# A change to a kernel

A Trainium2 kernel in raw Bass. Each change is traced through the code before it is run; then its result is given, and at the end why.

## The reference

~~~python
import numpy as np
import jax
import jax.numpy as jnp
def _softmax(x, axis=-1):
    return jax.nn.softmax(x, axis=axis)
def _gelu(x):
    return jax.nn.gelu(x, approximate=True)
def _silu(x):
    return jax.nn.silu(x)
def _sigmoid(x):
    return jax.nn.sigmoid(x)
def _layernorm(x, axis=-1, eps=1e-05):
    m = jnp.mean(x, axis=axis, keepdims=True)
    v = jnp.var(x, axis=axis, keepdims=True)
    return (x - m) / jnp.sqrt(v + eps)
def _scatter_add(tgt, idx, src, axis=0):
    return tgt.at[idx].add(src)
def _segment_sum(src, seg, n):
    return jax.ops.segment_sum(src, seg, n)
kernel_name = 'mk_sandwich_d1_jaxref_r8_b0f2b5'
def setup_inputs(seed: int=0):
    np.random.seed(seed)
    _w = jnp.asarray
    def _L0_attn_setup():
        import jax, jax.numpy as jnp
        import numpy as np
        D_MODEL = 256
        N_HEADS = 32
        N_KV_HEADS = 8
        HEAD_DIM = D_MODEL // N_HEADS
        N_GROUPS = N_HEADS // N_KV_HEADS
        THETA = 10000.0
        def _rope_tables(T, dim):
            inv_freq = 1.0 / THETA ** (jnp.arange(0, dim, 2, dtype=jnp.float32) / dim)
            t = jnp.arange(T, dtype=jnp.float32)
            freqs = jnp.outer(t, inv_freq)
            return (jnp.cos(freqs), jnp.sin(freqs))
        def _apply_rope(x, cos, sin):
            half = x.shape[-1] // 2
            x1, x2 = (x[..., :half], x[..., half:])
            c = cos[None, None, :, :]
            s = sin[None, None, :, :]
            return jnp.concatenate([x1 * c - x2 * s, x2 * c + x1 * s], axis=-1)
        key = jax.random.key(seed)
        ks = jax.random.split(key, 6)
        b, T = (2, 256)
        d = D_MODEL
        dkv = N_KV_HEADS * HEAD_DIM
        sc = 1.0 / np.sqrt(d)
        x = jax.random.normal(ks[0], (b, T, d), dtype=jnp.float32)
        Wq = jax.random.normal(ks[1], (d, d), dtype=jnp.float32) * sc
        Wk = jax.random.normal(ks[2], (d, dkv), dtype=jnp.float32) * sc
        Wv = jax.random.normal(ks[3], (d, dkv), dtype=jnp.float32) * sc
        Wo = jax.random.normal(ks[4], (d, d), dtype=jnp.float32) * sc
        b_out = jax.random.normal(ks[5], (d,), dtype=jnp.float32) * 0.01
        return {'x': x, 'Wq': Wq, 'Wk': Wk, 'Wv': Wv, 'Wo': Wo, 'b_out': b_out}
    _L0_attn_in = _L0_attn_setup()
    def _L0_ffn_setup():
        import jax, jax.numpy as jnp
        import numpy as np
        E, TOPK, H, I, NSH = (8, 2, 256, 640, 2)
        B, S = (2, 128)
        key = jax.random.key(seed)
        ks = jax.random.split(key, 8)
        sc = 0.02
        return {'x': jax.random.normal(ks[0], (B, S, H), dtype=jnp.float32), 'w_router': jax.random.normal(ks[1], (E, H), dtype=jnp.float32), 'wg': jax.random.normal(ks[2], (E, I, H), dtype=jnp.float32) * sc, 'wu': jax.random.normal(ks[3], (E, I, H), dtype=jnp.float32) * sc, 'wd': jax.random.normal(ks[4], (E, H, I), dtype=jnp.float32) * sc, 'sg': jax.random.normal(ks[5], (NSH, I, H), dtype=jnp.float32) * sc, 'su': jax.random.normal(ks[6], (NSH, I, H), dtype=jnp.float32) * sc, 'sd': jax.random.normal(ks[7], (NSH, H, I), dtype=jnp.float32) * sc}
    _L0_ffn_in = _L0_ffn_setup()
    _d = {'L0_attn_x': _L0_attn_in['x'], 'L0_attn_Wq': _L0_attn_in['Wq'], 'L0_attn_Wk': _L0_attn_in['Wk'], 'L0_attn_Wv': _L0_attn_in['Wv'], 'L0_attn_Wo': _L0_attn_in['Wo'], 'L0_attn_b_out': _L0_attn_in['b_out'], 'L0_ffn_w_router': _L0_ffn_in['w_router'], 'L0_ffn_wg': _L0_ffn_in['wg'], 'L0_ffn_wu': _L0_ffn_in['wu'], 'L0_ffn_wd': _L0_ffn_in['wd'], 'L0_ffn_sg': _L0_ffn_in['sg'], 'L0_ffn_su': _L0_ffn_in['su'], 'L0_ffn_sd': _L0_ffn_in['sd']}
    _x0 = _d['L0_attn_x']
    _d['L0_attn_x'] = jax.random.normal(jax.random.fold_in(jax.random.key(seed), 1), (8, 256, 256), dtype=_x0.dtype)
    del _x0
    return _d
def reference(L0_attn_x, L0_attn_Wq, L0_attn_Wk, L0_attn_Wv, L0_attn_Wo, L0_attn_b_out, L0_ffn_w_router, L0_ffn_wg, L0_ffn_wu, L0_ffn_wd, L0_ffn_sg, L0_ffn_su, L0_ffn_sd):
    def _L0_attn_ref(x, Wq, Wk, Wv, Wo, b_out):
        import jax, jax.numpy as jnp
        import numpy as np
        D_MODEL = 256
        N_HEADS = 32
        N_KV_HEADS = 8
        HEAD_DIM = D_MODEL // N_HEADS
        N_GROUPS = N_HEADS // N_KV_HEADS
        THETA = 10000.0
        def _rope_tables(T, dim):
            inv_freq = 1.0 / THETA ** (jnp.arange(0, dim, 2, dtype=jnp.float32) / dim)
            t = jnp.arange(T, dtype=jnp.float32)
            freqs = jnp.outer(t, inv_freq)
            return (jnp.cos(freqs), jnp.sin(freqs))
        def _apply_rope(x, cos, sin):
            half = x.shape[-1] // 2
            x1, x2 = (x[..., :half], x[..., half:])
            c = cos[None, None, :, :]
            s = sin[None, None, :, :]
            return jnp.concatenate([x1 * c - x2 * s, x2 * c + x1 * s], axis=-1)
        b, T, d = x.shape
        hd = HEAD_DIM
        q = (x @ Wq).reshape(b, T, N_HEADS, hd).transpose(0, 2, 1, 3)
        k = (x @ Wk).reshape(b, T, N_KV_HEADS, hd).transpose(0, 2, 1, 3)
        v = (x @ Wv).reshape(b, T, N_KV_HEADS, hd).transpose(0, 2, 1, 3)
        cos, sin = _rope_tables(T, hd)
        q = _apply_rope(q, cos, sin)
        k = _apply_rope(k, cos, sin)
        qg = q.reshape(b, N_KV_HEADS, N_GROUPS, T, hd)
        scores = jnp.einsum('bkgtd,bksd->bkgts', qg, k) / jnp.sqrt(jnp.asarray(hd, x.dtype))
        causal = jnp.tril(jnp.ones((T, T), dtype=bool))
        scores = jnp.where(causal[None, None, None, :, :], scores, jnp.asarray(-jnp.inf, x.dtype))
        attn = jax.nn.softmax(scores, axis=-1)
        ctx = jnp.einsum('bkgts,bksd->bkgtd', attn, v)
        ctx = ctx.reshape(b, N_HEADS, T, hd).transpose(0, 2, 1, 3).reshape(b, T, d)
        return ctx @ Wo + b_out
    def _L0_ffn_ref(x, w_router, wg, wu, wd, sg, su, sd):
        import jax, jax.numpy as jnp
        import numpy as np
        E, TOPK, H, I, NSH = (8, 2, 256, 640, 2)
        B, S = (2, 128)
        b, s, h = x.shape
        xt = x.reshape(-1, h)
        T = xt.shape[0]
        logits = jnp.einsum('th,eh->te', xt.astype(jnp.float32), w_router.astype(jnp.float32))
        scores = jax.nn.sigmoid(logits)
        topk_w, topk_i = jax.lax.top_k(scores, TOPK)
        topk_w = topk_w / jnp.sum(topk_w, axis=-1, keepdims=True)
        comb = jnp.zeros((T, E), dtype=xt.dtype)
        comb = comb.at[jnp.arange(T)[:, None], topk_i].add(topk_w.astype(xt.dtype))
        gate = jax.nn.silu(jnp.einsum('th,eih->tei', xt, wg))
        up = jnp.einsum('th,eih->tei', xt, wu)
        expert_out = jnp.einsum('tei,ehi->teh', gate * up, wd)
        out = jnp.einsum('te,teh->th', comb, expert_out)
        sgate = jax.nn.silu(jnp.einsum('th,jih->tji', xt, sg))
        sup = jnp.einsum('th,jih->tji', xt, su)
        out = out + jnp.einsum('tji,jhi->th', sgate * sup, sd)
        return out.reshape(b, s, h)
    x = L0_attn_x
    x = x + _layernorm(_L0_attn_ref(_layernorm(x, axis=-1), L0_attn_Wq, L0_attn_Wk, L0_attn_Wv, L0_attn_Wo, L0_attn_b_out), axis=-1)
    x = x + _layernorm(_L0_ffn_ref(_layernorm(x, axis=-1), L0_ffn_w_router, L0_ffn_wg, L0_ffn_wu, L0_ffn_wd, L0_ffn_sg, L0_ffn_su, L0_ffn_sd), axis=-1)
    return x
_drawn_inputs = setup_inputs
def setup_inputs(seed=0):
    import zlib
    import numpy as np
    out = dict(_drawn_inputs(seed))
    spreads = {}
    factors = {}
    for name, (base, spread) in spreads.items():
        noise = np.random.default_rng([zlib.crc32(name.encode()), seed]).standard_normal(out[name].shape)
        drawn = base * np.exp(spread * noise) if base else spread * noise
        out[name] = jnp.asarray(drawn.astype(out[name].dtype))
    for name, factor in factors.items():
        out[name] = (out[name] * factor).astype(out[name].dtype)
    return out
~~~

## The kernel

This version passes the check below. Parts that the changes do not touch are left out, as marked.

~~~python
from contextlib import ExitStack
import concourse.bass as bass
from concourse import mybir
# ... lines 4 to 9 stand in the diff
AXX = mybir.AxisListType.X
P = 128
NB = 8
NT = 16
NG = 8
NE = 8
IC = 5
TG = 4
SUB = (2 * NT * P + NE * (P - 1)) // P
WIDE = (SUB - NE + 1) // 2
SLIM = SUB - 2 * WIDE
UNITS = [u for _, u in sorted([((2 * k + 1) / (2 * WIDE), (2 * k, 2)) for k in range(WIDE)] +
                              [((2 * j + 1) / (2 * SLIM), (2 * WIDE + j, 1)) for j in range(SLIM)])]
NK = len(UNITS)
# ... lines 24 to 27 left out
LAST = len(CHUNKS)
# ... lines 29 to 63 left out
def first_of(q):
    return [c[0] for c in CHUNKS].index(q)
# ... lines 66 to 73 left out
def splits():
    at, first = [0], {}
# ... lines 76 to 80 left out
    for q in range(1, NK + 2):
        for m in range(IC):
            use = first.get((q, m), LAST + m)
# ... lines 84 to 95 left out
def plan():
# ... lines 97 to 100 left out
    halves, turns, turned, pairs, divided = [], [], [], [], []
# ... lines 102 to 217 left out
def banks(stages):
    use, after, lates, pair, count, ring, crossed = {}, {}, {}, {}, [0] * 8, [3, 4, 5, 6], 0
    for s in stages:
        if s[0] == "ring":
            ring = list(s[1])
        elif s[0] in ("mean", "f_qkv", "early", "late", "turn", "back", "b_turn", "b_out", "b_turn2", "b_route"):
# ... lines 224 to 232 left out
            else:
                count[b] += 1
                use[s] = (b, count[b])
                after[s] = wide
        elif s[0] == "up" and not DENSE <= s[1] < LAST:
            b = 2 * (s[1] % 2)
            for m in range(2):
                count[b + m] += 1
                use["up", s[1], m] = (b + m, count[b + m])
        elif s[0] == "up":
# ... lines 243 to 249 stand in the diff
            use[s] = (b, count[b])
        elif s[0] == "down" and CHUNKS[s[1]][1] == 0:
            for b in (4 + sequence(s[1]) % 2,) if DENSE <= s[1] < LAST else (4, 5):
                count[b] += 1
                use["down", s[1], b] = (b, count[b])
    return use, after, lates
class Waits:
    def __init__(self, eng):
        self.eng, self.known = eng, {}
    def wait_ge(self, sem, value):
        if value > self.known.get(sem, 0):
            self.eng.wait_ge(sem, value)
            self.known[sem] = value
def build(nc, x, xt, wqkv, wo, bout, wr, wsh, wa, wb, wc, rope, cf32, cbf, crf, out):
    ctx = ExitStack()
    with ctx:
        def sem(name):
            return ctx.enter_context(nc.semaphore(name))
        def sb(name, shape, dt, stack=ctx):
            return stack.enter_context(nc.sbuf_tensor(name, shape, dt))
        PS = ctx.enter_context(nc.psum_tensor("PS", [P, 4096], F32))
        def bank(b, lo=0, hi=512):
            return PS[:, 512 * b + lo:512 * b + hi]
        X1 = sb("X1", [P, NT, 256], F32)
        first = ExitStack()
        XT = sb("XT", [P, 2, NT * P], F32, first)
        first.close()
        XH = sb("XH", [P, 2, NT * P], F32R)
        XL = sb("XL", [P, 2, NT * P], F32R)
        RAW0 = sb("RAW0", [P, 3840], F32)
        BN = sb("BN", [P, 51, 6], F32)
        MV = sb("MV", [P, 51, 2], F32)
# ... lines 282 to 298 stand in the diff
        behind = ExitStack()
        CTX = sb("CTX", [P, 2, 2, 256], F32, behind)
        CTT = sb("CTT", [P, 2, 256], F32, behind)
        YY = sb("YY", [P, 2, 256], F32, behind)
# ... lines 303 to 308 left out
        EW = sb("EW", [P, NT, 2 * NE], F32, behind)
        behind.close()
        RAW1 = sb("RAW1", [P, 3840], F32)
        sb("rest", [P, 320], F32)
        att = ExitStack()
# ... lines 314 to 368 left out
        SL = sb("SL", [P, NT, NE], F32)
        EQ = sb("EQ", [P, NT, NE], F32)
# ... lines 371 to 375 left out
        LOF = sb("LOF", [P, 2, 2 * NT], F32)
        IDS = sb("IDS", [P, 2 * SUB], F32)
        XIDX = sb("XIDX", [P, SUB], U32)
# ... lines 379 to 389 stand in the diff
        d_x = [sem(f"d_x{b}") for b in range(NB)]
        d_q, d_k = ([sem(f"d_{n}{T}") for T in range(2)] for n in "qk")
        d_nm = [sem(f"d_nm{a}") for a in range(2)]
        d_cf, d_wq, d_rp, d_cb, d_wo, d_bo, d_wr, d_cr, d_out = (
            sem(n) for n in ("d_cf", "d_wq", "d_rp", "d_cb", "d_wo", "d_bo", "d_wr", "d_cr", "d_out"))
        d_raw = [[sem(f"d_raw{r}{k}") for k in range(3)] for r in range(2)]
        d_sh = [sem(f"d_sh{k}") for k in range(3)]
        d_xn, d_xg, d_ys = ([sem(f"{n}{k}") for k in range(2)] for n in ("d_xn", "d_xg", "d_ys"))
        d_yg = [sem(f"d_yg{i}") for i in range(NT)]
        picked = [sem(f"picked{k}") for k in range(2)]
        dn4, l_acc, o_z = sem("dn4"), sem("l_acc"), sem("o_z")
        zero, bare = sem("zero"), sem("bare")
        wo_s, wo_c, d_b3 = sem("wo_s"), sem("wo_c"), sem("d_b3")
        f_st, f_mv, f_ve, f_rs = (sem(n) for n in ("f_st", "f_mv", "f_ve", "f_rs"))
        d_xt = [sem(f"d_xt{b}") for b in range(NB)]
        centred = sem("centred")
        b_y, b_ve, b_rs, b_x1 = (sem(n) for n in ("b_y", "b_ve", "b_rs", "b_x1"))
        c_st, c_mv, c_ve, c_rs, c_x2, c_xh, c_nb = (sem(n) for n in ("c_st", "c_mv", "c_ve", "c_rs", "c_x2", "c_xh", "c_nb"))
        o_st, o_mv, o_ve, o_rs, o_n, o_y = (sem(n) for n in ("o_st", "o_mv", "o_ve", "o_rs", "o_n", "o_y"))
        r_a, r_r = sem("r_a"), sem("r_r")
        q_1, q_2, q_3, q_4 = (sem(f"q_{k}") for k in range(1, 5))
        k_1, k_2, k_3, k_4, k_5 = (sem(f"k_{k}") for k in range(1, 6))
# ... lines 412 to 417 stand in the diff
        stages = plan()
        use, after, lates = banks(stages)
        def parts_of(i):
# ... lines 421 to 437 left out
        def gathered(k):
            return 16 * sum(UNITS[j][1] for j in range(k % 2, k + 1, 2))
        def mixed(e, c):
            if 0 <= c:
                b, k = use["up", c, 1] if dense(c) else use["up", c]
                e.wait_ge(free[b], k)
# ... lines 444 to 451 left out
        def read(e, key):
            if key in use:
                b, k = use[key]
                e.wait_ge(free[b], k)
        def made(e, key):
            if key in use:
                b, k = use[key]
                e.wait_ge(full[b], k)
        block = ctx.enter_context(nc.Block())
        @block.tensor
        def _(eng):
# ... lines 463 to 465 left out
            def take(key):
                b, k = use[key]
                e.wait_ge(free[b], k - 1)
                e.wait_ge(n_m, after.get(key, 0))
                return b
            def half_turn(key, src, idn):
# ... lines 472 to 474 left out
                t.then_inc(full[c], 1)
# ... lines 476 to 480 left out
            def tops(k, c, a):
                for j in range(2):
                    at = 256 * j + 128 * a
# ... lines 484 to 490 left out
            def early(k):
# ... lines 492 to 494 left out
                if k < LEAD:
                    tops(k, c, 0).then_inc(top0, 1)
                    e.wait_ge(top0, k + 1)
                    tops(k, c, 1).then_inc(full[c], 1)
            def pass2(n):
# ... lines 500 to 513 left out
                if k < 64:
                    e.wait_ge(top0, k + 1)
                    tops(k, c, 1).then_inc(full[c], 1)
            def late(k):
# ... lines 518 to 520 left out
                e.wait_ge(free[c], f0)
                e.wait_ge(free[c + 1], f1)
# ... lines 523 to 530 left out
            def weigh(n):
# ... lines 532 to 538 left out
                for kb in range(2):
                    for r in range(4):
                        j, a = r // 2, r % 2
                        at = 1024 + 256 * a + 128 * j if kb else 512 * a + 256 * j
# ... lines 543 to 547 left out
            def up(c):
# ... lines 549 to 553 left out
                if dense(c):
                    tg = (c if c < DENSE else c - LAST) // IC
                    for t in range(4):
                        read(e, ("b_turn2", 4 * tg + t))
                    for m in range(2):
                        o = bank(take(("up", c, m)))
                        k6 = 0
                        for k in range(2):
                            at = 768 * ic + 256 * k + 128 * m
                            xh = XH[:, k, 512 * tg:512 * tg + 512]
                            xl = XL[:, k, 512 * tg:512 * tg + 512]
                            for l, r in ((hi, xh), (hi, xl), (lo, xh)):
                                t = mm(o, l[:, at:at + 128], r, k6 == 0, k6 == 5)
# ... lines 567 to 573 stand in the diff
                    k6 = 0
                    for k in range(2):
                        xh = XGH[:, (q - 1) % 2, 128 * k:128 * k + 128]
                        xl = XGL[:, (q - 1) % 2, 128 * k:128 * k + 128]
# ... lines 578 to 582 left out
                else:
                    for m in range(2):
                        o = bank(b, 256 * m, 256 * m + 256)
                        k6 = 0
                        for k in range(2):
                            at = 768 * ic + 256 * k + 128 * m
                            xh = XGH[:, (q - 1) % 2, 256 * k:256 * k + 256]
# ... lines 590 to 593 left out
                t.then_inc(full[b], 1)
            def cross(c):
# ... lines 596 to 599 left out
                t.then_inc(full[b], 1)
            def down(c):
# ... lines 602 to 606 left out
                for k in range(parts):
                    b = 4 + k // 2 if dense(c) else 4 + q % 2
                    lies = 0 if narrow(c) else k % 2
                    at = 768 * (ic + k) + 512 if narrow(c) else 768 * ic + 512
# ... lines 611 to 618 left out
                if c < NC - 1:
                    t.then_inc(dn, 1)
            def ranks():
# ... lines 622 to 624 left out
                c = take(("rank", 0))
                mm(bank(c, 0, 128), CR[:, 0:128], SELB[:, :, :], True)
                for t in range(NT - 1):
                    mm(bank(c, 8 * t + 8, 128).rearrange("p (t e) -> p t e", e=8), CR[:, 128:256],
                       SELB[:, t, :].unsqueeze(1).broadcast_to([P, NT - 1 - t, NE]), False)
                for t in range(NT):
                    m = mm(bank(c, 128, 136), CR[:, 128:256], SELB[:, t, :], False)
                m.then_inc(full[c], 1)
            def tokens():
                e.wait_ge(rt, 20)
                c = take(("token", 0))
# ... lines 636 to 650 stand in the diff
                    mm(bank(7, 256, 384), mean[:, :], mean[:, :], True)
            for s in stages:
                what, i = s[0], s[1]
                if what == "mean":
# ... lines 655 to 657 left out
                    c = take(s)
                    for k in range(2):
                        t = mm(bank(c, 0, 384), mean[:, :], WQ[:, k, :], k == 0, k == 1)
                    t.then_inc(full[c], 1)
                elif what == "f_qkv":
                    e.wait_ge(centred, 1)
                    read(e, ("mean", 0))
# ... lines 665 to 668 left out
                    t.then_inc(full[c], 1)
# ... lines 670 to 676 left out
                elif what == "turn":
                    e.wait_ge(n_3, i + 1)
                    c = take(s)
# ... lines 680 to 682 left out
                    t.then_inc(full[c], 1)
                elif what == "pass2":
                    pass2(i)
                elif what == "weigh":
# ... lines 687 to 693 stand in the diff
                        read(e, ("back", 4 * (i // 2) + k))
                    half_turn(s, CTX[:, i // 2 % 2, i % 2, :], identf)
                elif what == "b_out":
                    read(e, ("b_turn", i))
# ... lines 698 to 700 left out
                    c = take(s)
# ... lines 702 to 704 left out
                    t.then_inc(full[c], 1)
                elif what == "b_turn2":
                    e.wait_ge(c_x2, i + 1)
                    half_turn(s, YY[:, i % 2, :], identf)
                elif what == "b_route":
                    read(e, ("b_turn2", i))
                    e.wait_ge(wrs, 2)
                    c = take(s)
# ... lines 713 to 716 left out
                    t.then_inc(full[c], 1)
                elif what == "up":
                    up(i)
                elif what == "cross":
                    cross(i)
                elif what == "down":
                    down(i)
                elif what == "ring" and s[1][0] == 6:
                    e.wait_ge(ev, 32)
                elif what == "rank":
# ... lines 727 to 734 stand in the diff
            eng.dma_start(WQ[:, :, :], wqkv.rearrange("(k p) n -> p k n", p=P)).then_inc(d_wq, 16)
            def copy(o, i):
                return eng.activation(o, i, ACT.Copy)
            e.wait_ge(zero, 1)
            copy(YC[:, 0, 0:1], mean[:, 0:1])
# ... lines 740 to 746 stand in the diff
                    made(e, ("f_qkv", i))
                    e.wait_ge(f_rs, i + 1)
                    e.wait_ge(r_a, i - 1)
                    e.wait_ge(v_1, i - 1)
                    eng.activation(RQ[:, i % 2, :], bank(c, 0, 384), ACT.Copy, scale=RS[:, i:i + 1]).then_inc(free[c], 1)
                elif what == "k_first":
# ... lines 753 to 755 left out
                    if i < SOON:
                        e.wait_ge(d_q[T], 16 * (i // 2))
                        copy(Q[:, :, 0:3, :], R[:, 0:32, :].unsqueeze(2).broadcast_to([P, 32, 3, 8])).then_inc(q_1, 1)
                    e.wait_ge(d_k[T], 16 * (i // 2))
                    copy(K[:, :, 0, 1:6:2, :], R[:, 32:40, :].unsqueeze(2).broadcast_to([P, 8, 3, 8])).then_inc(k_1, 1)
                elif what == "k_third":
                    T, r, vb, v, R, Rt, Q, K = parts_of(i)
                    if i < SOON:
                        e.wait_ge(q_2, i + 1)
                        copy(Q[:, :, 3:5, :], Rt[:, 0:32, :].unsqueeze(2).broadcast_to([P, 32, 2, 8])).then_inc(q_3, 1)
                    e.wait_ge(k_2, i + 1)
                    copy(K[:, :, 0, 2:5:2, :], Rt[:, 32:40, :].unsqueeze(2).broadcast_to([P, 8, 2, 8])).then_inc(k_3, 1)
                elif what == "k_twice":
                    T = i % 2
                    e.wait_ge(k_5, i + 1)
                    copy(KC[:, T, :, 1, 0:48], KC[:, T, :, 0, 0:48]).then_inc(k_4, 1)
                elif what == "turned":
# ... lines 773 to 775 left out
                    copy(NMT[:, i % 2, :], bank(c, 0, 128).bitcast(BF16)[0:48, :]).then_inc(free[c], 1)
# ... lines 777 to 780 left out
                elif what == "weighed":
                    h = i
                    e.wait_ge(pv, 2 * h + 2)
                    made(e, ("back", h - 2))
                    copy(YC[:, h % 2, :], bank(7, 0, 256)).then_inc(ev, 1)
                elif what == "b_turned":
                    made(e, ("b_turn", i))
                    made(e, ("b_out", i - 2))
                    copy(CTT[:, i % 2, :], bank(c, 0, 256)).then_inc(free[c], 1)
# ... lines 790 to 796 stand in the diff
                    e.wait_ge(c_nb, i + 1)
                    eng.activation(YY[:, i % 2, :], X1[:, i, :], ACT.Identity, bias=BN[:, 16 + i, 1:2], scale=RS[:, 32 + i:33 + i]).then_inc(c_x2, 1)
                elif what == "b_high":
                    made(e, ("b_turn2", i))
                    copy(XH[:, :, 128 * i:128 * i + 128],
                         bank(c, 0, 256).rearrange("p (k t) -> p k t", k=2)).then_inc(c_xh, 1)
                elif what == "b_kept":
                    made(e, ("b_route", i))
                    copy(EW[:, i, :], bank(c, 0, 16)).then_inc(free[c], 1)
                elif what == "split":
                    q, m = s[1], s[2]
                    if 0 < q <= NK:
# ... lines 809 to 816 left out
                    else:
                        e.wait_ge(dn, user(q - 2, m) + 1)
                    copy(WH[q % 2][:, 768 * m:768 * m + 768], RAW[raw_of(q)][:, 768 * m:768 * m + 768]).then_inc(w_hi, 1)
                elif what == "up":
                    n = wide_of(i)
                    b, k = use["up", i, 0] if dense(i) else use["up", i]
                    e.wait_ge(full[b], k)
                    mixed(e, i - 2)
                    ss = SS[:, i % 2, 0:n].rearrange("p (i f) -> p i f", f=128) if narrow(i) else SS[:, i % 2, 0:n]
                    eng.activation(ss, both(i, bank(b))[0], ACT.Silu).then_inc(free[b] if dense(i) else silu, 1)
                elif what == "hh":
                    n = wide_of(i)
                    e.wait_ge(dn, i - 3)
                    if narrow(i):
                        made(e, ("cross", i))
                        copy(HH[:, i % 4, 0:n], bank(use["cross", i][0], 0, n)).then_inc(h_hi, 1)
                    else:
# ... lines 834 to 844 stand in the diff
                    b, k = use["down", first_of(q + 1), 4 + sequence(i) % 2]
                    e.wait_ge(dn, i + 1)
                    if q >= 2:
                        e.wait_ge(d_ys[q % 2], 16 * (q // 2))
                    copy(YO[:, q % 2, 0:n, :].rearrange("p q d -> p (q d)"), bank(b, 0, 256 * n)).then_inc(free[b], 1)
                elif what == "pick" and s[2] == 1:
                    t0, n = PICKS[i]
                    e.wait_ge(picked[i], 1)
                    es = ES[:, t0:t0 + n, :].rearrange("p t e -> p (t e)")
                    eng.activation(es, es, ACT.Exp, scale=-1.0).then_inc(picked[i], 1)
        @block.vector
        def _(eng):
# ... lines 857 to 886 left out
            def second(i):
                T, r, vb, v, R, Rt, Q, K = parts_of(i)
                e.wait_ge(q_1, i + 1)
                eng.tensor_tensor(Rt[:, 0:32, :], R[:, 0:32, :], Q[:, :, 0, :], ALU.subtract).then_inc(q_2, 1)
                e.wait_ge(k_1, i + 1)
                eng.tensor_tensor(Rt[:, 32:40, :], R[:, 32:40, :], K[:, :, 0, 1, :], ALU.subtract).then_inc(k_2, 1)
            def third(i):
# ... lines 894 to 898 left out
                eng.tensor_tensor(Q[:, :, 5, :], Rt[:, 0:32, :], Q[:, :, 3, :], ALU.subtract).then_inc(q_4, 1)
            def fourth(i):
                T, r, vb, v, R, Rt, Q, K = parts_of(i)
                e.wait_ge(k_3, i + 1)
                eng.tensor_tensor(K[:, :, 0, 0, :], Rt[:, 32:40, :], K[:, :, 0, 2, :], ALU.subtract).then_inc(k_5, 1)
            def maxima(k, part):
# ... lines 905 to 907 left out
                if part == 0:
                    c = use["early", k][0]
                    made(e, ("early", k))
                    eng.tensor_reduce(o, bank(c).rearrange("p (h t) -> p h t", t=128), AXX, ALU.max, negate=True).then_inc(free[c], 1)
# ... lines 912 to 916 left out
            def divide(k):
# ... lines 918 to 925 left out
                eng.tensor_tensor(CTX[:, b % 2, :, 64 * a:64 * a + 64].rearrange("p t (h d) -> p t h d", d=8), src[:, :, :, 0:8],
                                  RC[:, :, :].unsqueeze(3).broadcast_to([P, 2, 8, 8]), ALU.mult).then_inc(free[c], 1)
            def prepare(k):
                if k < 3:
# ... lines 930 to 935 left out
                    eng.tensor_scalar(src[:, :], src[:, :], MV[:, 48 + k, 0:1], None, ALU.subtract, ALU.bypass).then_inc(wo_c, 1)
                elif k == 3:
# ... lines 938 to 940 left out
                    eng.tensor_tensor(BR[:, 0, :], BO[0:1, :], BB[:, 0, :], ALU.subtract).then_inc(wo_c, 1)
                elif k == 4:
# ... lines 943 to 945 left out
                    eng.tensor_tensor(BB[:, 2, :], BR[:, 0, :], BB[:, 1, :], ALU.subtract).then_inc(wo_c, 1)
                elif k == 5:
# ... lines 948 to 951 left out
                    eng.tensor_tensor(WRX[:, :, 1, :], w, WRX[:, :, 0, :].bitcast(F32), ALU.subtract).then_inc(wrs, 1)
# ... lines 953 to 986 left out
            def places():
                te = "p (t e) -> p t e"
                c, n = use["rank", 0]
                rank = bank(c, 0, 128).rearrange(te, e=8)
# ... lines 991 to 995 left out
                eng.tensor_scalar(FST[:, 0:1], CUM[:, 0, 7:8], 2.0, float(SUB - NE), ALU.mult, ALU.max).then_inc(lay, 1)
                eng.tensor_tensor(EQ[:, :, :], rank, BACK1[:, 0, :].unsqueeze(1).broadcast_to([P, NT, NE]), ALU.is_ge).then_inc(free[c], 1)
# ... lines 998 to 1004 left out
                e.wait_ge(free[c], n)
                eng.tensor_tensor(EQ[:, :, :], EQ[:, :, :], BACK1[:, 1, :].unsqueeze(1).broadcast_to([P, NT, NE]), ALU.mult).then_inc(lay, 1)
# ... lines 1007 to 1010 left out
            def choose(k):
# ... lines 1012 to 1069 left out
                elif k == 13:
# ... lines 1071 to 1076 left out
                    eng.scalar_tensor_tensor(out=EB[:, 0, :], in0=EB[:, 0, :], scalar=NE - 0.5, in1=EB[:, 0, :], op0=ALU.is_lt, op1=ALU.mult).then_inc(rs_, 1)
# ... lines 1078 to 1080 left out
                    eng.tensor_scalar(EB[:, 0, :], EB[:, 0, :], float(NE - 1), float(P), ALU.min, ALU.mult).then_inc(rs_, 1)
# ... lines 1082 to 1085 left out
                elif k == 20:
                    c = use["token", 0][0]
                    made(e, ("token", 0))
                    eng.tensor_copy(IDS[:, :], bank(c, 0, 2 * SUB)).then_inc(free[c], 1)
                    e.wait_ge(free[c], use["token", 0][1])
# ... lines 1091 to 1098 left out
            def up(c):
# ... lines 1100 to 1105 left out
                e.wait_ge(full[b], k)
# ... lines 1107 to 1111 left out
                eng.tensor_tensor(hf, ss, both(c, bank(b))[1], ALU.mult).then_inc(free[b], 1)
            def combine(c):
                tg = (c if c < DENSE else c - LAST) // IC
                e.wait_ge(dn, c + 1)
                for q in (2, 3, 0, 1) if c == DENSE - 1 else range(4):
# ... lines 1117 to 1124 left out
                    if q % 2:
                        t.then_inc(free[b], 1)
            def mix(i):
                tg, q = i // 4, i % 4
                b, k = use["down", IC * tg, 4 + q // 2]
                e.wait_ge(free[b], k)
# ... lines 1131 to 1136 left out
            for s in stages:
                what, i = s[0], s[1]
                if what == "mean":
                    c = use[s][0]
                    made(e, s)
                    for k in range(2):
                        eng.tensor_tensor(WQ[:, k, :], WQ[:, k, :], bank(c, 0, 384), ALU.subtract).then_inc((centred, free[c])[k], 1)
# ... lines 1144 to 1176 left out
                elif what == "b_low":
                    c, k = use["b_turn2", i]
                    e.wait_ge(c_xh, i + 1)
                    eng.tensor_tensor(XL[:, :, 128 * i:128 * i + 128], bank(c, 0, 256).rearrange("p (k t) -> p k t", k=2),
                                      XH[:, :, 128 * i:128 * i + 128].bitcast(F32), ALU.subtract).then_inc(free[c], 1)
                elif what == "prepare":
                    prepare(i)
                elif what == "split":
# ... lines 1185 to 1187 left out
                    eng.tensor_tensor(WL[q % 2][:, c], RAW[raw_of(q)][:, c], WH[q % 2][:, c].bitcast(F32), ALU.subtract).then_inc(w_lo, 1)
                elif what == "pick" and s[2] != 1:
                    pick(i, s[2])
                elif what == "choose":
                    choose(i)
                elif what == "up":
                    up(i)
                elif what == "hl":
                    n = wide_of(i)
                    e.wait_ge(h_hi, i + 1)
                    if narrow(i):
                        c = use["cross", i][0]
                        eng.tensor_tensor(HL[:, i % 4, 0:n], bank(c, 0, n), HH[:, i % 4, 0:n].bitcast(F32), ALU.subtract).then_inc(free[c], 1)
# ... lines 1201 to 1210 stand in the diff
                    if dense(i) and ends(i) and i not in (DENSE - 1, NC - 1):
                        combine(i)
                elif what == "combine":
                    combine(i)
                elif what == "o_stats":
                    q = i % 4
                    b, k = use["down", LAST + IC * (i // 4), 4 + q // 2]
                    e.wait_ge(free[b], k)
# ... lines 1219 to 1221 left out
                elif what == "last":
                    t = i - LAST4
                    b = use["down", NC - IC, 4 + t // 2][0]
# ... lines 1225 to 1233 left out
                    if i >= NT - 2:
                        e.wait_ge(o_mv, i + 1)
                        eng.tensor_scalar(ACC[:, i, :], ACC[:, i, :], MV[:, i, 0:1], None, ALU.subtract, ALU.bypass).then_inc(l_acc, 1)
# ... lines 1237 to 1245 left out
        def _(eng):
# ... lines 1247 to 1263 left out
            def neg(m, part):
# ... lines 1265 to 1273 left out
                elif part == 1:
                    e.wait_ge(n_0, m + 1)
                    eng.tensor_tensor(nr, src, nb[:, :, :, 0, :], ALU.subtract).then_inc(n_1, 1)
# ... lines 1277 to 1279 left out
                else:
                    e.wait_ge(n_2, m + 1)
                    eng.tensor_tensor(nb[:, :, :, 2, :], nr, nb[:, :, :, 1, :], ALU.subtract).then_inc(n_3, 1)
            def weights(q, k):
                lo, hi = PIECES[k]
                e.wait_ge(w_idx, 1)
                if q == 2:
                    made(e, ("token", 0))
# ... lines 1288 to 1290 left out
                                       bass.IndirectOffsetOnAxis(ap=WIDX[:, q - 1:q], axis=0)).then_inc(d_raw[q % 2][k], 16)
            def block_rows(k):
                e.wait_ge(rt, 21)
# ... lines 1294 to 1304 stand in the diff
                e.wait_ge(dn, LAST)
                if i == NT - 1:
                    e.wait_ge(ymix, 2)
# ... lines 1308 to 1316 left out
            for s in stages:
# ... lines 1318 to 1341 left out
                elif s == ("choose", 13):
                    for k in range(3):
                        weights(1, k)
                elif s == ("choose", 20):
                    block_rows(0)
                    block_rows(1)
                    for k in range(3):
# ... lines 1349 to 1356 stand in the diff
                elif what == "mix" and i < NT - 3:
                    results(i + 3)
                elif what in ("o_stats", "last"):
# ... lines 1360 to 1365 left out
        def _(eng):
# ... lines 1367 to 1370 left out
            def load_xt(b):
                eng.dma_start(XT[:, :, 256 * b:256 * b + 256],
                              xt[:, 256 * b:256 * b + 256].rearrange("(k p) t -> p k t", p=P)).then_inc(d_xt[b], 16)
            load_xt(0)
            load_x(0)
            eng.dma_start(ROPE[:, :, :], rope).then_inc(d_rp, 16)
            eng.dma_start(CB[:, :].bitcast(mybir.dt.uint16), cbf).then_inc(d_cb, 16)
            e.wait_ge(d_wq, 16)
# ... lines 1379 to 1389 stand in the diff
                    e.wait_ge(w_lo, IC * (NK - 1) + hi)
                eng.dma_start(RAW[raw_of(q)][:, 768 * lo:768 * hi], wsh[j, :, 768 * lo:768 * hi]).then_inc(d_sh[k], 16)
            for s in stages:
# ... lines 1393 to 1410 left out
                elif what == "turned":
                    b, h = i // 2, i % 2
                    read(e, ("turn", i))
# ... lines 1414 to 1418 left out
                elif what == "prepare" and i == 4:
                    e.wait_ge(wo_c, 7)
                    e.wait_ge(bare, 3)
# ... lines 1422 to 1429 stand in the diff
                    b, k = use["down", first_of(q + 1), 4 + sequence(i) % 2]
                    e.wait_ge(free[b], k)
                    eng.dma_start(YS[P * u:P * (u + n), :].rearrange("(q p) d -> p q d", p=P), YO[:, q % 2, 0:n, :]).then_inc(d_ys[q % 2], 16)
                elif what == "split" and i == NK - 1 and s[2] == 4:
                    for k in range(3):
                        shared(1, NK + 1, k)
# ... lines 1436 to 1506 left out
~~~

## The check

Each version is built for the chip and then run in the instruction-level simulator with its race detector on. The run must end, and the outputs must be finite and agree with the reference within bounds. A version can fail by a data race, a semaphore race, a deadlock, NaN or inf, wrong values, a read of memory that it has not written, or a refusal by the build. The simulator fills memory that was never written with NaN and refuses most reads of bytes that still belong to an earlier tile.

## Change 1, to the kernel above

~~~diff
--- before.py
+++ after.py
@@ -4,6 +4,7 @@
 F32 = mybir.dt.float32
 F32R = mybir.dt.float32r
 BF16 = mybir.dt.bfloat16
+U16 = mybir.dt.uint16
 U32 = mybir.dt.uint32
 ALU = mybir.AluOpType
 ACT = mybir.ActivationFunctionType
@@ -243,7 +244,7 @@
             b = s[1] % 4
             count[b] += 1
             use[s] = (b, count[b])
-        elif s[0] in ("rank", "token", "xt", "cross"):
+        elif s[0] in ("rank", "token", "cross"):
             b = 6 + crossed % 2
             crossed += 1
             count[b] += 1
@@ -282,17 +283,21 @@
         VE = sb("VE", [P, 48], F32)
         RS = sb("RS", [P, 48], F32)
         mhalf = sb("mhalf", [P, 1], F32)
-        CF = sb("CF", [P, 512], F32)
-        identf = CF[:, 0:128]
-        LT = CF[:, 128:192]
-        iota = CF[:, 192:320]
-        pcol = CF[:, 320:321]
-        tvec = CF[:, 321:353]
-        LT256 = CF[:, 361:425]
-        k256 = CF[:, 425:441]
-        units = CF[:, 441:441 + 2 * NK]
-        CR = sb("CR", [P, 256], BF16)
-        ES = sb("ES", [P, NT, NE], F32)
+        identf = sb("IDF", [P, 128], F32)[:, :]
+        tables = ExitStack()
+        CF = sb("CF", [P, 384], F32, tables)
+        LT = CF[:, 0:64]
+        iota = CF[:, 64:192]
+        pcol = CF[:, 192:193]
+        tvec = CF[:, 193:225]
+        LT256 = CF[:, 233:297]
+        k256 = CF[:, 297:313]
+        units = CF[:, 313:313 + 2 * NK]
+        CR = sb("CR", [P, 256], BF16, tables)
+        ES = sb("ES", [P, NT, NE], F32, tables)
+        tables.close()
+        XT16 = sb("XT16", [P, 2, 2, 2, 128], U16)
+        sb("rest2", [P, 128], F32)
         CMB = sb("CMB", [P, NT, NE], F32)
         WRF = sb("WRF", [P, 16], F32)
         WRX = sb("WRX", [P, 2, 2, 8], F32R)
@@ -379,11 +384,17 @@
         GE = sb("GE", [P, 2, NK, NE], F32)
         EB = sb("EB", [P, 2, NK], F32)
         WIDX = sb("WIDX", [P, NK], U32)
-        XG = sb("XG", [P, 2, 2, 256], F32)
+        halves = ExitStack()
+        YH = sb("YH", [P, 2, 2, 256], U16, halves)
+        halves.close()
+        XG = sb("XG", [P, 2, 2, 512], U16)
         XGH = sb("XGH", [P, 2, 512], F32R)
+        whole = ExitStack()
+        X32 = sb("X32", [P, 2, 512], F32, whole)
+        whole.close()
         XGL = sb("XGL", [P, 2, 512], F32R)
         YO = sb("YO", [P, 2, 2, 256], F32)
-        XN2 = nc.dram_tensor("xn2", (NT * P, 256), F32, kind="Internal").ap()
+        XN2 = nc.dram_tensor("xn2", (NT * P, 512), U16, kind="Internal").ap()
         YS = nc.dram_tensor("ys", (SUB * P, 256), F32, kind="Internal").ap()
         full = [sem(f"full{b}") for b in range(8)]
         free = [sem(f"free{b}") for b in range(8)]
@@ -412,6 +423,7 @@
         v_1 = sem("v_1")
         n_0, n_1, n_2, n_3 = (sem(f"n_{k}") for k in range(4))
         right0, top0, laid, n_m, scored, expd, pv, sums, zeroed, ev = (sem(n) for n in ("right0", "top0", "laid", "n_m", "scored", "expd", "pv", "sums", "zeroed", "ev"))
+        y_16, d_t, x_32, x_lo = (sem(n) for n in ("y_16", "d_t", "x_32", "x_lo"))
         wrs, w_hi, w_lo, h_hi, h_lo, dn, rt, x_hi, ymix = (
             sem(n) for n in ("wrs", "w_hi", "w_lo", "h_hi", "h_lo", "dn", "rt", "x_hi", "ymix"))
         silu, rs_, w_idx, lay = sem("silu"), sem("slots"), sem("w_idx"), sem("lay")
@@ -567,7 +579,7 @@
                                 k6 += 1
                         t.then_inc(full[use["up", c, m][0]], 1)
                     return
-                read(e, ("xt", q - 1))
+                e.wait_ge(x_lo, q)
                 b = take(("up", c))
                 if narrow(c):
                     o = bank(b, 0, 256 * n)
@@ -636,15 +648,6 @@
                 for j in range(2 * NT):
                     m = mm(bank(c, 0, 2 * SUB), ALO[:, j, :], OHV[:, j, :, :].rearrange("p v s -> p (v s)"), j == 0, j == 2 * NT - 1)
                 m.then_inc(full[c], 1)
-            def turn_block(k):
-                n = UNITS[k][1]
-                e.wait_ge(d_xg[k % 2], gathered(k))
-                c = take(("xt", k))
-                for q in range(n):
-                    for h in range(2):
-                        at = 128 * n * h + 128 * q
-                        t = eng.transpose(bank(c, at, at + 128), XG[:, k % 2, q, 128 * h:128 * h + 128], identf)
-                t.then_inc(full[c], 1)
             def idle(s):
                 counts = WARM[s[0]]
                 for _ in range(counts[s[1]] if s[1] < len(counts) else 0):
@@ -687,7 +690,7 @@
                     weigh(i)
                 elif what == "back":
                     e.wait_ge(ev, i + 1)
-                    e.wait_ge(d_cf, 16)
+                    e.wait_ge(d_cf, 32)
                     half_turn(s, YC[:, i % 2, :], identf)
                 elif what == "b_turn":
                     for k in range(4):
@@ -727,8 +730,6 @@
                     ranks()
                 elif what == "token":
                     tokens()
-                elif what == "xt":
-                    turn_block(i)
         @block.scalar
         def _(eng):
             e = Waits(eng)
@@ -740,7 +741,7 @@
             for s in stages:
                 what, i = s[0], s[1]
                 made_by = {"f_taken": "f_qkv", "turned": "turn",
-                           "b_turned": "b_turn", "b_taken": "b_out", "b_high": "b_turn2", "b_kept": "b_route", "xt": "xt"}.get(what)
+                           "b_turned": "b_turn", "b_taken": "b_out", "b_high": "b_turn2", "b_kept": "b_route"}.get(what)
                 if made_by:
                     c, k = use[made_by, i]
                 if what == "f_taken":
@@ -790,7 +791,7 @@
                 elif what == "b_taken":
                     made(e, ("b_out", i))
                     made(e, ("b_turn2", i - 2))
-                    e.wait_ge(d_xn[i % 2], 16 * (i // 2))
+                    e.wait_ge(y_16, i - 1)
                     copy(YY[:, i % 2, :], bank(c, 0, 256)).then_inc(b_y, 1)
                     eng.activation(bank(c, 0, 256), bank(c, 0, 256), ACT.Square, accum_out=BN[:, 16 + i, 0:1]).then_inc(free[c], 1)
                 elif what == "b_norm2":
@@ -834,11 +835,9 @@
                         mixed(e, i)
                         copy(HH[:, i % 4, 0:n], HF[:, i % 2, 0:n]).then_inc(h_hi, 1)
                 elif what == "xt":
-                    made(e, s)
-                    if i >= 2:
-                        e.wait_ge(dn, first_of(i))
+                    e.wait_ge(x_32, 2 * i + 2)
                     n = 256 * UNITS[i][1]
-                    copy(XGH[:, i % 2, 0:n], bank(c, 0, n)).then_inc(x_hi, 1)
+                    copy(XGH[:, i % 2, 0:n], X32[:, i % 2, 0:n]).then_inc(x_hi, 1)
                 elif what == "down" and not dense(i) and ends(i):
                     q = sequence(i) - 1
                     n = UNITS[q][1]
@@ -1201,10 +1200,9 @@
                     else:
                         eng.tensor_tensor(HL[:, i % 4, 0:n], HF[:, i % 2, 0:n], HH[:, i % 4, 0:n].bitcast(F32), ALU.subtract).then_inc(h_lo, 1)
                 elif what == "xt":
-                    c, k = use[s]
                     e.wait_ge(x_hi, i + 1)
                     n = 256 * UNITS[i][1]
-                    eng.tensor_tensor(XGL[:, i % 2, 0:n], bank(c, 0, n), XGH[:, i % 2, 0:n].bitcast(F32), ALU.subtract).then_inc(free[c], 1)
+                    eng.tensor_tensor(XGL[:, i % 2, 0:n], X32[:, i % 2, 0:n], XGH[:, i % 2, 0:n].bitcast(F32), ALU.subtract).then_inc(x_lo, 1)
                 elif what == "mix":
                     mix(i)
                 elif what == "down":
@@ -1294,11 +1292,19 @@
                 for t in range(2):
                     e.wait_ge(d_xn[t], 16 * NT // 2)
                 if k >= 2:
-                    made(e, ("xt", k - 2))
+                    e.wait_ge(d_t, 16 * (k - 1))
                 u, n = UNITS[k]
                 for q in range(n):
                     eng.indirect_dma_start(XG[:, k % 2, q, :], None, XN2,
                                            bass.IndirectOffsetOnAxis(ap=XIDX[:, u + q:u + q + 1], axis=0)).then_inc(d_xg[k % 2], 16)
+            def joined(k):
+                n = UNITS[k][1]
+                e.wait_ge(d_t, 16 * (k + 1))
+                if k >= 2:
+                    e.wait_ge(dn, first_of(k))
+                x = X32[:, k % 2, 0:256 * n].bitcast(U16).rearrange("p (k q t h) -> p h k q t", k=2, q=n, h=2)
+                for h in range(2):
+                    eng.tensor_copy(x[:, h], XT16[:, 0:n, h, :, :].rearrange("p q k t -> p k q t")).then_inc(x_32, 1)
             def results(i):
                 e.wait_ge(d_ys[0], 16 * ((NK + 1) // 2))
                 e.wait_ge(d_ys[1], 16 * (NK // 2))
@@ -1349,8 +1355,14 @@
                         weights(2, k)
                 elif what == "split" and 0 < i < NK - 1 and s[2] in (1, 3, 4):
                     weights(i + 2, s[2] // 2)
-                elif what == "xt" and i < NK - 2:
-                    block_rows(i + 2)
+                elif what == "xt":
+                    joined(i)
+                    if i < NK - 2:
+                        block_rows(i + 2)
+                elif what == "b_norm2":
+                    e.wait_ge(c_x2, i + 1)
+                    e.wait_ge(d_xn[i % 2], 16 * (i // 2))
+                    eng.tensor_copy(YH[:, i % 2, :, :], YY[:, i % 2, :].bitcast(U16).rearrange("p (c h) -> p h c", h=2)).then_inc(y_16, 1)
                 elif what == "mix" and i == 0:
                     for t in range(4):
                         results(t)
@@ -1379,11 +1391,18 @@
             load_xt(1)
             load_x(1)
             def constants():
-                eng.dma_start(CF[:, :], cf32).then_inc(d_cf, 16)
+                eng.dma_start(identf, cf32[:, 0:128]).then_inc(d_cf, 16)
+                eng.dma_start(CF[:, :], cf32[:, 128:512]).then_inc(d_cf, 16)
                 eng.dma_start(WO[:, :, :], wo.rearrange("(k p) n -> p k n", p=P)).then_inc(d_wo, 16)
                 eng.dma_start(BO[:, :], bout).then_inc(d_bo, 16)
                 eng.dma_start(WRF[:, :], wr).then_inc(d_wr, 16)
                 eng.dma_start(CR[:, :].bitcast(mybir.dt.uint16), crf).then_inc(d_cr, 16)
+            def across(k):
+                n = UNITS[k][1]
+                e.wait_ge(x_32, 2 * k)
+                e.wait_ge(d_xg[k % 2], gathered(k))
+                eng.dma_start_transpose(XT16[:, 0:n, :, :, :].rearrange("p q h k t -> p (q h k) t").bitcast(BF16),
+                                        XG[:, k % 2, 0:n, :].rearrange("p q c -> p (q c)").bitcast(BF16)).then_inc(d_t, 16)
             def shared(j, q, k):
                 lo, hi = PIECES[k]
                 if q:
@@ -1422,8 +1441,12 @@
                     for r in range(3):
                         eng.dma_start(B3[r:r + 1, :], BB[:, r, :]).then_inc(d_b3, 16)
                 elif what == "b_norm2":
-                    e.wait_ge(c_x2, i + 1)
-                    eng.dma_start(XN2[128 * i:128 * i + 128, :], YY[:, i % 2, :]).then_inc(d_xn[i % 2], 16)
+                    e.wait_ge(y_16, i + 1)
+                    eng.dma_start(XN2[128 * i:128 * i + 128, :], YH[:, i % 2, :, :].rearrange("p h c -> p (h c)")).then_inc(d_xn[i % 2], 16)
+                elif s == ("choose", 20):
+                    across(0)
+                elif what == "xt" and i < NK - 1:
+                    across(i + 1)
                 elif what == "down" and not dense(i) and ends(i):
                     q = sequence(i) - 1
                     u, n = UNITS[q]
~~~

### Trace

1. The hunks, in the diff's order.
- `U16` is named.
- `banks`: "xt" leaves the bank 6/7 rotation.
- `identf` gets its own tensor `IDF`. `CF` (384 wide, offsets less 128), `CR` and `ES` go on the stack `tables`, which closes. `XT16` and `rest2` are allocated after it.
- `YH` is on a closed stack, followed by `XG` (now U16). `X32` is on a closed stack, followed by `XGL`. `XN2` becomes U16, 512 wide.
- New semaphores: `y_16`, `d_t`, `x_32`, `x_lo`.
- Tensor: `up` waits on `x_lo`; `turn_block` and its stage go; "back" waits `d_cf` 32.
- Scalar: "b_taken" waits `y_16`; "xt" copies `X32` to `XGH`.
- Vector: "xt" reads `X32`, writes `XGL`, increments `x_lo`.
- GpSimd: `block_rows` waits `d_t`; `joined` is new; "b_norm2" fills `YH`.
- Sync: two loads on `d_cf`; `across` (DMA transpose); the `XN2` store reads `YH`.

2. Constants. `SUB` = (4096 + 1016) // 128 = 39, `WIDE` = 16, `SLIM` = 7, `NK` = 23. `units` ends at 313 + 46 = 359, inside 384. Every old offset less 128 gives the new one (192→64, 361→233, 441→313).

3. Which tensors share bytes? A tensor allocated after a stack closes takes the freed bytes. Per partition:
- `CF` 1536 + `CR` 512 + `ES` 512 = 2560 bytes; `XT16` 2·2·2·128·2 = 2048, plus `rest2` 512, gives 2560. `XT16` lies on `CF` and `CR`, and `ES` lies under the unused `rest2`.
- `YH` is 2048 bytes and `XG` 4096: `YH` lies on slot 0 of `XG`.
- `X32` and `XGL` are 4096 bytes each and coincide.

The old block was 2048 + 512 + 512 = 3072 bytes; the new one is 512 + 2560 = 3072. `XG` stays 4096. SBUF does not grow.

4. Does `d_cf` still mean "landed"? `constants` now issues two DMAs, each `.then_inc(d_cf, 16)`. The Trainium skill, DMA: Bandwidth & Descriptors, states that a DMA's semaphore climbs by one per engine as each finishes, and that two DMAs in flight on one semaphore can together fill a count of 16 before the first has landed. So 32 is the only safe count. The tensor wait before the transpose that reads `identf` is raised to `e.wait_ge(d_cf, 32)`, which is right. That is the only `d_cf` wait the diff alters. `CF` also has readers on other engines: `LT`, `iota`, `pcol`, `tvec`, `LT256`, `k256` and `units` are routing tables, and `places` and `choose` are on the vector engine. The bodies of `places`, `choose` and `pick` are left out. A wait there on `d_cf` would still stand at 16, since the passing version never passes 16, and both DMAs could meet it. Those readers could also be ordered through the tensor engine, as `made(e, ("token", 0))` is. The printed lines show no remaining wait at 16, so the suspicion stays open and unproven.

5. `YY` and `YH`. GpSimd "b_norm2" i waits `c_x2` ≥ i+1 for the scalar write of `YY[:, i % 2]`, and `d_xn[i % 2]` ≥ 16·(i // 2) for the store that last read the slot of `YH`.
- i = 0, 1: wait 0.
- i = 2: 16, the store of tile 0.
- i = 15: 112, seven earlier odd stores.

Sync waits `y_16` ≥ i+1 before the store. Scalar "b_taken" i overwrites `YY` after `y_16` ≥ i−1, the copy of tile i−2, and after `made(e, ("b_turn2", i - 2))`. These two readers of the slot are covered.

6. `YH` against `XG`. `block_rows` keeps `e.wait_ge(d_xn[t], 16 * NT // 2)` = 128 on both semaphores: eight stores each, all complete. Each store followed its `y_16`, so every access to `YH` precedes the first gather into those bytes.

7. `XT16` against `CF` and `CR`. `across(0)` waits `d_xg[0]` ≥ `gathered(0)`, and that gather follows `e.wait_ge(rt, 21)`. `CR` is read by `ranks`, which precedes `tokens` on the tensor engine; `choose(20)` has `made(e, ("token", 0))`, and `rt` 21 comes one past the 20 that `tokens` awaits. The `rt` increment in step 20 and readers of `CF` (`units`, `pcol` for `WIDX`) are in lines left out. The stage order puts `weights(1, k)`, behind `w_idx`, at ("choose", 13) on the same GpSimd queue ahead of `block_rows(0)`, so the weight indices exist before the overwrite.

8. The transpose pipeline, by hand. `XT16` has one slot.
- `across(0)`: `x_32` ≥ 0; `d_t` → 16.
- `joined(0)`: waits 16; two copies, `x_32` → 2; then `block_rows(2)` waits `d_t` ≥ 16, so `across(0)` has finished reading `XG` slot 0.
- `across(1)`: `x_32` ≥ 2, both reads of `XT16` done; `d_t` → 32.
- k = 11: `joined(11)` waits 192; `block_rows(13)` waits 16·12 = 192, which is `across(11)`, the last reader of slot 1.
- k = 22: `across(22)` is issued at "xt" 21 (21 < `NK - 1`); `joined(22)` waits 368 = 23·16.

Each `across(k)` follows `joined(k-1)`, which followed the completion of `across(k-1)`, so only one DMA is ever in flight on `d_t`, and all transposes form one stream from sync.

9. The waits that left with `turn_block`. `d_xg` moves to `across`; `take(("xt", k))` has no bank left to guard. The scalar wait `dn` ≥ `first_of(i)` moves into `joined`, and scalar inherits it through `x_32` ≥ 2i+2. It now also guards `X32`, which is `XGL`: the matmuls of unit k−2 read that slot, and they follow `x_lo` ≥ k−1 and precede the `down` counted. `dn` increments sit on matmuls, which the Trainium skill, TensorE: Matmul & The Clock Gate, states finish in program order.

10. In-place subtraction. GpSimd writes `X32`, scalar reads it after `x_32`, vector reads it after `x_hi` ≥ i+1 and writes the same addresses as `XGL`, element for element. Tensor reads `XGL` after `x_lo` ≥ q, unit q−1. Each name is written before it is read. The two copies in `joined` write alternate 2-byte halves, so their bytes are disjoint.

11. Could it deadlock? `across(i+1)` needs `joined(i)` and `block_rows(i+1)`, the latter issued at "xt" i−1. `joined(k)` needs `across(k)`, issued at "xt" k−1, and `dn` of earlier chunks, which scalar awaited at the same stage before. The waits on `across` and `block_rows` point to an earlier stage. Removing "xt" from `crossed` shifts banks and counts for "cross" consistently, since all users read `use`.

12. Values. `YH` holds the low halves of 256 channels, then the high halves; a row of `XN2` is (h, k, c). The source of `across` has column blocks (q h k) of 128, matching the destination `p (q h k) t`. `joined` interleaves back to (k q t), the old `at = 128 * n * h + 128 * q`. U16 values stay below 2^24, so a copy through fp32 is exact. The same DMA page allows the transpose from sync, 2-byte dtype, into SBUF, with a partition count divisible by 16; all hold. The halves viewed as BF16 can form NaN patterns; the DMA only moves them, and the Trainium skill does not say how the simulator regards such data.

13. Weighing. No printed line yields a fault on every schedule. Open risks, by order met: a build refusal of the three-dimensional `dma_start_transpose`, a leftover `d_cf` wait at 16, a NaN check on the BF16 view, a late read of `CF`. The riskiest new access is the `across(0)` write over `CF` and `CR`, closed by `e.wait_ge(d_xg[k % 2], gathered(k))` behind `e.wait_ge(rt, 21)`. The version is expected to pass, with modest confidence.

Verdict before the run: it passes the check (chance of passing: 52 in 100).

### Result

The version produced NaN or inf.

~~~text
NonfiniteError: XG has 262 nan elements, 0.19989013671875%
~~~

## Trying a fix

Steps 12 and 13 name this risk: the 262 elements of `XG` are 0.19989% of 128 × 1024, the whole source of an `across` with n = 2, viewed as BF16. The repair must move the halves under their own dtype, U16, at both ends.

~~~diff
--- before.py
+++ after.py
@@ -1402,6 +1402,6 @@
                 e.wait_ge(x_32, 2 * k)
                 e.wait_ge(d_xg[k % 2], gathered(k))
-                eng.dma_start_transpose(XT16[:, 0:n, :, :, :].rearrange("p q h k t -> p (q h k) t").bitcast(BF16),
-                                        XG[:, k % 2, 0:n, :].rearrange("p q c -> p (q c)").bitcast(BF16)).then_inc(d_t, 16)
+                eng.dma_start_transpose(XT16[:, 0:n, :, :, :].rearrange("p q h k t -> p (q h k) t"),
+                                        XG[:, k % 2, 0:n, :].rearrange("p q c -> p (q c)")).then_inc(d_t, 16)
             def shared(j, q, k):
                 lo, hi = PIECES[k]
~~~

Every 16-bit pattern is a finite integer as U16, so the low halves of fp32 numbers no longer count as NaN, and the transpose still moves the same 2-byte elements into the same places. Shapes, semaphores and bytes stay as they were. The main risk is a build refusal, since the Trainium skill's page on DMA lists bf16 and fp16 for the transpose. A late fault that the early stop hid, such as a `d_cf` wait left at 16, also remains possible. Chance of passing: 72 in 100.

The patched version passed the check.

The run confirms that integer views at both ends pass the build and the check; the patched version was not run on a chip. The patch quiets the check: the program moves the same bytes to the same places with the same waits. It gives up no overlap and no part of the change. "must move" with "at both ends" is untested: no run changed one end alone. The printed code shows no other place to mend.

## Why change 1 failed

The rule comes from the message and from the patch that changed only the views: the simulator refuses NaN in a DMA source viewed as a float, even one that is only moved. High halves of finite values are finite bf16; a low half is mantissa bits, near uniform, and 2 × 127 = 254 of the 65536 patterns are bf16 NaN.

Before the change `XG` was F32 and held whole finite words, which `turn_block` transposed. Likely only the checker objects to the BF16 view.

The trace in hindsight. Step 12 left open whether data that is only moved escapes the check, and it never counted. A wide unit has 65536 low halves, so about 254 NaN patterns are expected on every schedule, and the check lists NaN as a way to fail.

So step 13 is false in "No printed line yields a fault on every schedule". It listed this practically certain event as one open risk among unproven ones, and named the `across(0)` write as the riskiest access instead. The printed code offered a hint: `CB` and `CR`, 16-bit tables, are loaded through `.bitcast(mybir.dt.uint16)`, an integer view.

The lines behind the suspicion about `d_cf` are unchanged in the patched version, and its run reported no race. The counts in steps 2, 3, 5 and 8 hold on recount.

To carry over. When a change splits fp32 words into 16-bit halves and views them as bf16 for a move, count how many low halves fall on NaN patterns (254 in 65536). The simulator refuses them in a float-typed DMA operand although nothing computes on them.
